# A change to a kernel

A Trainium2 kernel in raw Bass. Each change is traced through the code before it is run; then its result is given, and at the end why.

## The inputs

From the reference program:

~~~python
kernel_name = 'mk_cond_resid_d2_seqx_r2_8d4c5d'
~~~

The reference program's inputs, by name, type and shape:

~~~text
x: float32 [8, 1024, 512]
itok_BxS_0_999: int32 [8, 1024]
itok_BxS_0_4: int32 [8, 1024]
cond_512: float32 [8, 256]
cond_64: float32 [8, 64]
fside_Bx32_0: float32 [8, 32]
mask_BxS_ik0: int32 [8, 1024]
L0_cond_pw_g: float32 [500, 512]
L0_cond_pw_b: float32 [500, 512]
L0_cond_cp_g: float32 [5, 512]
L0_cond_cp_b: float32 [5, 512]
L0_cond_tm_g: float32 [5, 512]
L0_cond_tm_b: float32 [5, 512]
L0_cond_ms_g: float32 [3, 512]
L0_cond_ms_b: float32 [3, 512]
L0_cond_mem_W1: float32 [256, 512]
L0_cond_mem_b1: float32 [512]
L0_cond_mem_W2: float32 [512, 512]
L0_cond_mem_b2: float32 [512]
L0_cond_mem_g: float32 [512]
L0_cond_mem_be: float32 [512]
L0_cond_noi_W1: float32 [64, 512]
L0_cond_noi_b1: float32 [512]
L0_cond_noi_W2: float32 [512, 512]
L0_cond_noi_b2: float32 [512]
L0_cond_noi_g: float32 [512]
L0_cond_noi_be: float32 [512]
L0_cond_res_W1: float32 [32, 512]
L0_cond_res_b1: float32 [512]
L0_cond_res_W2: float32 [512, 512]
L0_cond_res_b2: float32 [512]
L0_cond_res_g: float32 [512]
L0_cond_res_be: float32 [512]
L0_cond_int_W1: float32 [3072, 512]
L0_cond_int_b1: float32 [512]
L0_cond_int_W2: float32 [512, 512]
L0_cond_int_b2: float32 [512]
L0_cond_int_g: float32 [512]
L0_cond_int_be: float32 [512]
L0_cond_aw: float32 [6]
L1_cond_weight: float32 [512, 512]
L1_cond_bias: float32 [512]
L1_cond_affine_w: float32 [512, 256]
L1_cond_affine_b: float32 [512]
~~~

## The kernel

This version passes the check below. Parts that the changes do not touch are left out, as marked.

~~~python
from contextlib import ExitStack
import concourse.bass as bass
from concourse import mybir
F32 = mybir.dt.float32
F32R = mybir.dt.float32r
I32 = mybir.dt.int32
U16 = mybir.dt.uint16
ALU = mybir.AluOpType
ACT = mybir.ActivationFunctionType
AX = mybir.AxisListType
P = 128
D = 512
C = D // P
BATCH, SEQ = 8, 1024
TOKENS = BATCH * SEQ
TILES = TOKENS // P
GROUP = 512
TPG = GROUP // P
GROUPS = TOKENS // GROUP
KINDS, SCALES = 5, 3
QUAD = 32
TROWS = 3 * QUAD
EPS = 1e-5
DEMOD_EPS = 1e-8
CLAMP = 256.0
GAIN = 1.0 / 16.0
MAGIC = 1597463007.0
COL_G, COL_BE, COL_B2, COL_BIAS, COL_AFFB, COL_B1 = range(6)
GBUF, GCBUF = 3, 1
def bank_uses():
    uses = [("rows", 0)] + [("gt", 0, c) for c in range(4)] + [("gs", 0, c) for c in range(3)]
    uses += [("h", 0, 0), ("gs", 0, 3), ("h", 0, 1), ("mlp_h",), ("h", 0, 2), ("h", 0, 3)]
    uses += [("mlp_c",), ("batch",), ("dsum",), ("rows", 1), ("dcoef",)] + [("gt", 1, c) for c in range(3)]
    for i in range(1, GROUPS):
        uses += [("gt", i, 3), ("gs", i, 0), ("gs", i, 1), ("var", i - 1), ("gs", i, 2), ("gs", i, 3)]
        if i + 1 < GROUPS:
            uses += [("rows", i + 1)] + [("gt", i + 1, c) for c in range(3)]
    return uses + [("var", GROUPS - 1), ("root", GROUPS - 1)]
def build(nc, x, x_turned, sel, idx_pw, idx_k, pw_table, cp_table, mlp_x, mem_w1, noi_res_w1, mlp_w2, mlp_rows, row_src,
          tab_src, int_w1, int_w2, cols_in, b2_row, aw, weight_t, affine_t, eye, sel_cmp, out):
    with ExitStack() as ctx:
        def sb(name, shape, dt=F32):
            return ctx.enter_context(nc.sbuf_tensor(name, shape, dt))
        def sem(name):
            return ctx.enter_context(nc.semaphore(name))
        wname = ("t", "s", "h", "x", "w2", "l1")
        rname = ("a", "b", "c")
        with ExitStack() as before:
            def early(name, shape):
                return before.enter_context(nc.sbuf_tensor(name, shape, F32))[:]
# ... lines 51 to 98 left out
        b2_in, row_raw = ug[:, 2, :], ug[:, 3, 0:3 * C * QUAD]
        tab_raw = {"t": tmp["b"][0:TROWS, 0, :], "s": tmp["b"][0:TROWS, 1, :]}
        aff_raw, gc_stage = early_hi["l1"][:, 0:2, :], {1: early_hi["l1"][:, 2, :], 2: early_hi["l1"][:, 3, :]}
        gb_stage = raw_w["l1"][:, 0:2, :]
# ... lines 103 to 114 left out
        pre = ctx.enter_context(nc.psum_tensor("pre", [P, C, GROUP], F32))
        uy = ctx.enter_context(nc.psum_tensor("uy", [P, 2, GROUP], F32))
        turn = ctx.enter_context(nc.psum_tensor("turn", [P, 2, GROUP], F32))
# ... lines 118 to 145 left out
        q_done, gate_done, h_hi, h_lo = sem("q_done"), sem("gate_done"), sem("h_hi"), sem("h_lo")
        halves_apart, halves_joined = sem("halves_apart"), sem("halves_joined")
        halves_turned = [sem(f"halves_turned_{j}") for j in range(TPG)]
        v_done, rows_hi, rows_ready, b_used = sem("v_done"), sem("rows_hi"), sem("rows_ready"), sem("b_used")
# ... lines 150 to 162 left out
        def after(eng, s, n):
            if n > 0:
                eng.wait_ge(s, n)
        def filled(eng, *use):
            eng.wait_ge(turn_filled, use_of[use] + 1)
            return turn[:, use_of[use] % 2, :]
        def u_use(i, o):
            return 8 * i + o - (C if i == GROUPS - 1 else 0)
        def y_use(i, o):
            return 8 * i + C + o + (C if i == GROUPS - 2 else 0)
        def y_place(i, o):
            return tmp["b"][:, o, :] if i == GROUPS - 2 else ug[:, o, :]
        def x1_ring(i):
            return "c" if i == GROUPS - 1 else "a"
        def last_read(use):
            k = use[0]
            if k in ("gt", "gs"):
                return (t_raw if k == "gt" else s_raw), use[1] * C + use[2] + 1
            if k == "h":
                return h_lo, use[1] * TPG + use[2] + 1
            if k in ("var", "rows"):
                return (var_read if k == "var" else v_done), use[1] + 1
            return {"mlp_h": (style_ready, 1), "mlp_c": (cT_ready, 3), "batch": (bias_ready, 1),
                    "dsum": (dsum_copied, 1), "dcoef": (dco_in, 1)}[k]
        def xt_tile(t):
            return x_stage[t] if t in x_stage else xt[:, t % 2, :]
        def xt_arrived(eng, t):
            if t in x_stage:
                eng.wait_ge(ld[f"x{t}"], 16)
            else:
                eng.wait_ge(xt_loaded[t % 2], 16 * (t // 2 + 1 - (t > 3)))
        def gb_slot(t):
            return t - (t > 3)
        def gb_tile(t):
            return gb_stage if t == 3 else gb[:, gb_slot(t) % GBUF]
        def gb_sem(t):
            return ld["gb3"] if t == 3 else gb_loaded[gb_slot(t) % GBUF]
        def gb_arrived(eng, t):
            eng.wait_ge(gb_sem(t), 16 if t == 3 else 16 * (gb_slot(t) // GBUF + 1))
        def gc_tile(t):
            return gc_stage[t] if t in gc_stage else gc[:, t % GCBUF, :]
        def gc_sem(t):
            return ld[f"gc{t}"] if t in gc_stage else gc_loaded[t % GCBUF]
        def gc_arrived(eng, t):
            eng.wait_ge(gc_sem(t), 16 if t < 3 else 16 * (t - 1))
        h_high = lo["c"][:].rearrange("p j (c t) -> p j c t", c=C)
        h_rest = hi["c"][:].rearrange("p j (c t) -> p j c t", c=C)
        def apart(t):
            return gb_tile(t)[:, 0, :].bitcast(U16)
        def turned(t):
            i, j = t // TPG, t % TPG
            place = whole["b"][:, 3 - j, :] if j < 2 or (j == 2 and i > 1) else tmp["c"][:, j, :]
            return place.bitcast(U16)
        def turn_landed(eng, t):
            eng.wait_ge(halves_turned[t % TPG], 16 * (t // TPG))
        def xT_arrived(eng, i, c):
            eng.wait_ge(xT_loaded[i % 2][c], 16 * (i // 2 + 1))
        flat = "p c d -> p (c d)"
        block = ctx.enter_context(nc.Block())
        @block.sync
        def _(sp):
            def put(name, place, source):
                sp.dma_start(place, source).then_inc(ld[name], 16)
            def square(w):
                return w.rearrange("(c p) d -> p c d", p=P)
            def w1_part(k):
                return square(int_w1[k * D:(k + 1) * D, :])
            def put_part(n, k, part):
                some = C // len(w_loaded[n])
                sp.dma_start(raw_w[n][:, part * some:(part + 1) * some, :], w1_part(k)[:, part * some:(part + 1) * some, :]).then_inc(
                    w_loaded[n][part], 16)
            def load_xt(t):
                if t > 3:
                    sp.wait_ge(a1_done, t - 3 if t < 6 else t - 1)
                sp.dma_start(xt_tile(t), x[t * P:(t + 1) * P, :]).then_inc(xt_loaded[t % 2], 16)
            def load_xT(i, c):
                if i > 1:
                    sp.wait_ge(out_stored[c], 16 * (i - 1))
                sp.dma_start(xT[:, i % 2, c, :], x_turned[c * P:(c + 1) * P, i * GROUP:(i + 1) * GROUP]).then_inc(
                    xT_loaded[i % 2][c], 16)
            def load_sel(i):
                after(sp, rows_ready, i)
                sp.dma_start(sel_in[:], sel[:, i * GROUP:(i + 1) * GROUP]).then_inc(sel_loaded, 16)
            def store(i, c):
                sp.wait_ge(y_done, i * C + c + 1)
                sp.dma_start(out[c * P:(c + 1) * P, i * GROUP:(i + 1) * GROUP], xT[:, i % 2, c, :]).then_inc(out_stored[c], 16)
            def turn_tile(t):
                i, j = t // TPG, t % TPG
                sp.wait_ge(halves_apart, t - TPG + 1)
                if j < 2 or (j == 2 and i > 1):
                    sp.wait_ge(pre_ready, i * C)
                else:
                    sp.wait_ge(u_ready, i * C)
                sp.dma_start_transpose(turned(t).rearrange("p (g k) -> p g k", k=P), apart(t)).then_inc(halves_turned[j], 16)
# ... lines 257 to 294 left out
            for i in range(GROUPS):
                if i + 1 < GROUPS:
# ... lines 297 to 317 left out
                    if i:
# ... lines 319 to 323 left out
                        turn_tile(f + 2)
                else:
                    turn_tile(i * TPG + 3)
            for i in (GROUPS - 2, GROUPS - 1):
# ... lines 328 to 332 left out
        def _(pool):
            nc.gpsimd.memset(half[:], -0.5).then_inc(half_set, 1)
            pool.wait_ge(half_set, 1)
            def gather_gb(t):
                if t > 3:
                    k = gb_slot(t) - GBUF
                    b = k + (k > 2)
                    if b < TPG:
                        pool.wait_ge(turn_filled, use_of["h", 0, b] + 1)
                    else:
                        turn_landed(pool, b)
                pool.indirect_dma_start(gb_tile(t).rearrange("p n d -> p (n d)"), None, pw_table,
                                        bass.IndirectOffsetOnAxis(pw_ids[:, t:t + 1], 0)).then_inc(gb_sem(t), 16)
            def gather_gc(t):
                if t > 2:
                    pool.wait_ge(q_done, 1 if t == 3 else t)
                pool.indirect_dma_start(gc_tile(t), None, cp_table,
                                        bass.IndirectOffsetOnAxis(k_ids[:, t:t + 1], 0)).then_inc(gc_sem(t), 16)
            def rstd_x(t):
                if t >= 4:
                    pool.wait_ge(a_done, t - 3)
                pool.wait_ge(x_var, t + 1)
                nc.gpsimd.tensor_tensor(stat[:, t % 4, 0:1], vex[:, t % 4, :], half[:], ALU.pow).then_inc(x_rstd, 1)
            def rstd_a(t):
                pool.wait_ge(a_var, t + 1)
                after(pool, gate_done, t - 1)
                nc.gpsimd.tensor_tensor(ra[:, t % 2, :], vea[:, t % 2, :], half[:], ALU.pow).then_inc(a_rstd, 1)
            def low_h_weights(c):
                pool.wait_ge(hi_done["h"], c + 1)
                nc.gpsimd.tensor_tensor(w_lo["h"][:, c, :], raw_w["h"][:, c, :], w_hi["h"][:, c, :].bitcast(F32),
                                        ALU.subtract).then_inc(lo_done["h"], 1)
# ... lines 364 to 398 left out
            for i in range(1, GROUPS):
                f = (i + 1) * TPG
                more = i + 1 < GROUPS
                gather_gb(f - 1)
                gather_gc(f - 1)
                rstd_a(f - 1)
                if more:
                    rstd_x(f)
                    gather_gb(f)
# ... lines 408 to 412 left out
                    gather_gc(f + 1)
                    rstd_a(f + 1)
                    gather_gc(f + 2)
                    rstd_x(f + 2)
                    rstd_x(f + 3)
                    rstd_a(f + 2)
            pool.wait_ge(var_read, GROUPS)
            nc.gpsimd.tensor_tensor(last_root, last_var, half[:].to_broadcast([P, TPG]), ALU.pow).then_inc(last_rstd, 1)
        @block.scalar
        def _(act):
            def put(name, place, source):
                act.dma_start(place, source).then_inc(ld[name], 16)
            def high(n, c, scale):
                act.wait_ge(w_loaded[n][c * len(w_loaded[n]) // C], 16)
                nc.scalar.activation(w_hi[n][:, c, :], raw_w[n][:, c, :], ACT.Copy, scale=scale).then_inc(hi_done[n], 1)
            def table_high(n):
                act.wait_ge(ld[f"tab_{n}"], 16)
                nc.scalar.activation(tab[n][:], tab_raw[n], ACT.Copy).then_inc(tab_hi[n], 1)
            def gate(t):
                act.wait_ge(q_done, t + 1)
                act.wait_ge(a_rstd, t + 1)
                nc.scalar.activation(gb_tile(t)[:, 1, :], gb_tile(t)[:, 0, :], ACT.Copy, scale=ra[:, t % 2, :]).then_inc(gate_done, 1)
            def split_t(i, c):
                act.wait_ge(t_raw, i * C + c + 1)
                nc.scalar.activation(hi["a"][:, c, :], tmp["a"][:, c, :], ACT.Copy).then_inc(t_hi, 1)
            def split_s(i, c):
                act.wait_ge(s_raw, i * C + c + 1)
                if i and c > 1 - (i > 1):
                    act.wait_ge(halves_joined, (i - 1) * TPG + 4 - c)
                nc.scalar.activation(hi["b"][:, c, :], tmp["b"][:, c, :], ACT.Copy).then_inc(s_hi, 1)
            def part_halves(t):
                act.wait_ge(gate_done, t + 1)
                nc.scalar.activation(apart(t).rearrange("p (s d) -> p s d", s=2), gb_tile(t)[:, 1, :].bitcast(U16).rearrange("p (d s) -> p s d", s=2),
                                     ACT.Copy).then_inc(halves_apart, 1)
            def join_halves(t):
                turn_landed(act, t)
                act.wait_ge(u_ready, t // TPG * C)
                nc.scalar.activation(whole["c"][:, t % TPG, :].bitcast(U16).rearrange("p (d s) -> p s d", s=2),
                                     turned(t).rearrange("p (s d) -> p s d", s=2), ACT.Copy).then_inc(halves_joined, 1)
            def split_h(i, j):
                if i == 0:
                    src = filled(act, "h", i, j)
                else:
                    act.wait_ge(halves_joined, (i - 1) * TPG + j + 1)
                    src = whole["c"][:, j, :]
                nc.scalar.activation(lo["c"][:, j, :], src, ACT.Copy).then_inc(h_hi, 1)
            def split_x(i, c):
                xT_arrived(act, i, c)
                act.wait_ge(s_used, i * C + c + 1)
                nc.scalar.activation(hi["b"][:, c, :], xT[:, i % 2, c, :], ACT.Copy).then_inc(x_hi, 1)
            def split_rows(i):
                act.wait_ge(v_done, i + 1)
                after(act, b_used, i)
                nc.scalar.activation(rows[:], sel_in[:].bitcast(F32), ACT.Copy).then_inc(rows_hi, 1)
            def hidden(i, o):
                act.wait_ge(pre_ready, i * C + o + 1)
                act.wait_ge(h_used, (i + 1) * C)
                nc.scalar.activation(tmp["c"][:, o, :], pre[:, o, :], ACT.Silu, bias=biasc[:, o, i // 2:i // 2 + 1]).then_inc(hid_raw, 1)
                act.wait_ge(hid_raw, i * C + o + 1)
                nc.scalar.activation(hi["c"][:, o, :], tmp["c"][:, o, :], ACT.Copy).then_inc(hid_hi, 1)
            def u_out(i, o):
                act.wait_ge(u_ready, i * C + o + 1)
                if o < 3:
                    after(act, root_ready, i)
                else:
                    act.wait_ge(sq_added, 3 * i + 1)
                nc.scalar.activation(sq[o], uy[:, u_use(i, o) % 2, :], ACT.Square, bias=b2c[:, 0, o:o + 1]).then_inc(sq_done, 1)
                after(act, y_done, min(i - 1, GROUPS - 3) * C + o + 1)
                nc.scalar.activation(ug[:, o, :], uy[:, o % 2, :], ACT.Identity, bias=b2c[:, 1, o:o + 1],
                                     scale=cols[:, COL_G, o:o + 1]).then_inc(uy_read, 1)
            def split_sum(i):
                act.wait_ge(sq_added, 3 * i + 3)
                nc.scalar.activation(sum_r[:, 0, :], sq0[:], ACT.Copy).then_inc(sum_hi, 1)
            def read_var(i):
                bank = filled(act, "var", i)
                nc.scalar.activation(sq[2], bank, ACT.Copy).then_inc(var_read, 1)
            def add_be(i, c):
                act.wait_ge(x_lo, i * C + c + 1)
                nc.scalar.activation(xT[:, i % 2, c, :], xT[:, i % 2, c, :], ACT.Identity, bias=cols[:, COL_BE, c:c + 1]).then_inc(xbe_done, 1)
            def split_x1(i, c):
                act.wait_ge(x1_raw, i * C + c + 1)
                if i + 1 < GROUPS:
                    act.wait_ge(t_used, (i + 1) * C + c + 1)
                else:
                    act.wait_ge(u_ready, GROUPS * C)
                nc.scalar.activation(hi[x1_ring(i)][:, c, :], xT[:, i % 2, c, :], ACT.Copy, scale=style[:, c, i // 2:i // 2 + 1]).then_inc(x1_hi, 1)
            def y_out(i, o):
                act.wait_ge(y_ready, i * C + o + 1)
                act.wait_ge(x1_raw, i * C + o + 1)
                if i == GROUPS - 2:
                    act.wait_ge(pre_ready, GROUPS * C)
                bank = pre[:, o, :] if i == GROUPS - 1 else uy[:, o % 2, :]
                nc.scalar.activation(y_place(i, o), bank, ACT.Identity, bias=cols[:, COL_BIAS, o:o + 1],
                                     scale=dcoef[:, o, i // 2:i // 2 + 1]).then_inc(uy_read, 1)
# ... lines 507 to 514 left out
            act.wait_ge(vmat_set, 1)
            nc.scalar.activation(vmat[:], tmp["a"][:, 0, 0:2], ACT.Copy).then_inc(vmat_ready, 1)
            act.wait_ge(aw_max, 1)
            nc.scalar.activation(soft[:, 1, :], soft[:, 0, :], ACT.Exp, bias=soft[:, 2, 0:1]).then_inc(aw_exp, 1)
# ... lines 519 to 530 left out
            high("s", 0, wsm[:, 5:6])
            split_s(0, 0)
            high("s", 1, wsm[:, 5:6])
            split_s(0, 1)
            gate(0)
            high("s", 2, wsm[:, 5:6])
            act.wait_ge(mlp1_mm, 1)
            nc.scalar.activation(mh[TROWS:P, :], uy[TROWS:P, 0, :], ACT.Copy).then_inc(mlp_act, 1)
            split_s(0, 2)
            split_h(0, 0)
            high("s", 3, wsm[:, 5:6])
            act.wait_ge(mlp1_add, 1)
            nc.scalar.activation(mh[0:TROWS, :], mh[0:TROWS, :], ACT.Silu).then_inc(mlp_act, 1)
            gate(1)
            split_s(0, 3)
            split_h(0, 1)
            gate(2)
            act.wait_ge(w_loaded["h"][0], 16)
            nc.scalar.activation(raw_w["h"], raw_w["h"], ACT.Copy, scale=wsm[:, 0:1]).then_inc(h_scaled, 1)
            act.wait_ge(h_scaled, 1)
            split_h(0, 2)
            for c in range(C):
                high("h", c, 1.0)
            gate(3)
            act.wait_ge(ld["row"], 16)
            nc.scalar.activation(row_hi, row_raw.rearrange("p (n c r) -> p n c r", n=3, c=C), ACT.Copy).then_inc(row_hi_done, 1)
            split_h(0, 3)
            split_x(0, 0)
            split_x(0, 1)
# ... lines 560 to 589 left out
            gate(5)
            part_halves(4)
            act.wait_ge(b2_ready, 1)
            filled(act, "dcoef")
            u_out(0, 0)
            split_t(1, 0)
            u_out(0, 1)
            part_halves(5)
            add_be(0, 0)
            split_t(1, 1)
            add_be(0, 1)
            u_out(0, 2)
            add_be(0, 2)
            add_be(0, 3)
            gate(6)
            part_halves(6)
            for i in range(1, GROUPS):
                n, more = i + 1, i + 1 < GROUPS
                t = i * TPG
                u_out(i - 1, 3)
                split_t(i, 2)
                join_halves(t)
                split_t(i, 3)
                split_sum(i - 1)
                split_s(i, 0)
                split_h(i, 0)
                join_halves(t + 1)
                split_h(i, 1)
                join_halves(t + 2)
                split_s(i, 1)
                read_var(i - 1)
                split_h(i, 2)
                gate(t + 3)
                part_halves(t + 3)
                split_s(i, 2)
                split_s(i, 3)
                join_halves(t + 3)
                split_h(i, 3)
                for c in range(C):
                    split_x1(i - 1, c)
                for c in range(C):
                    split_x(i, c)
                if more:
                    y_out(i - 1, 0)
                    y_out(i - 1, 1)
                    gate(n * TPG)
                    y_out(i - 1, 2)
                    part_halves(n * TPG)
                    gate(n * TPG + 1)
                    y_out(i - 1, 3)
                    part_halves(n * TPG + 1)
                for o in range(C):
                    hidden(i, o)
                if more:
                    split_rows(n)
                u_out(i, 0)
                if more:
                    split_t(n, 0)
                    gate(n * TPG + 2)
                u_out(i, 1)
                if more:
                    part_halves(n * TPG + 2)
                add_be(i, 0)
                if more:
                    split_t(n, 1)
                add_be(i, 1)
                u_out(i, 2)
                add_be(i, 2)
                add_be(i, 3)
            i = GROUPS - 1
            u_out(i, 3)
            y_out(i - 1, 0)
            y_out(i - 1, 1)
            split_x1(i, 0)
            split_x1(i, 1)
            y_out(i - 1, 2)
            split_x1(i, 2)
            y_out(i - 1, 3)
            split_x1(i, 3)
            for o in range(C):
                y_out(i, o)
        @block.vector
        def _(dve):
            steps = [0]
            def link(ins):
                steps[0] += 1
                ins.then_inc(step, 1)
                dve.wait_ge(step, steps[0])
            def low(n, c, scale):
                dve.wait_ge(hi_done[n], c + 1)
                nc.vector.scalar_tensor_tensor(out=w_lo[n][:, c, :], in0=raw_w[n][:, c, :], scalar=scale, in1=w_hi[n][:, c, :].bitcast(F32),
                                               op0=ALU.mult, op1=ALU.subtract).then_inc(lo_done[n], 1)
            def low_table(n):
                dve.wait_ge(tab_hi[n], 1)
                q = slice(QUAD, 2 * QUAD)
                nc.vector.tensor_tensor(tab[n][q, :], tab_raw[n][q, :], tab[n][q, :].bitcast(F32), ALU.subtract).then_inc(tab_ready[n], 1)
            def x_moment(t):
                xt_arrived(dve, t)
                link(nc.vector.bn_stats(raw6[:, 0, :], xt_tile(t)))
                link(nc.vector.bn_aggr(mvx[:, t % 4, :], raw6[:, 0, :]))
                nc.vector.tensor_scalar(vex[:, t % 4, :], mvx[:, t % 4, 1:2], EPS, None, ALU.add).then_inc(x_var, 1)
            def expand_stat(t):
                dve.wait_ge(x_rstd, t + 1)
                link(nc.vector.scalar_tensor_tensor(out=stat[:, t % 4, 1:2], in0=mvx[:, t % 4, 0:1], scalar=-1.0, in1=stat[:, t % 4, 0:1],
                                                    op0=ALU.mult, op1=ALU.mult))
                if t >= TPG:
                    dve.wait_ge(turn_filled, use_of["rows", t // TPG - 1] + 1)
                src = stat[:, t % 4, :].unsqueeze(1).unsqueeze(3).to_broadcast([P, 3, 4, 8])
                nc.vector.tensor_copy(expand[:, t % 4], src).then_inc(e_ready, 1)
            def first_norm(t):
                dve.wait_ge(x_rstd, t + 1)
                gb_arrived(dve, t)
                g, b = gb_tile(t)[:, 0, :], gb_tile(t)[:, 1, :]
                nc.vector.scalar_tensor_tensor(out=g, in0=xt_tile(t), scalar=mvx[:, t % 4, 0:1], in1=g,
                                               op0=ALU.subtract, op1=ALU.mult).then_inc(a1_done, 1)
                dve.wait_ge(a1_done, t + 1)
                nc.vector.scalar_tensor_tensor(out=g, in0=g, scalar=stat[:, t % 4, 0:1], in1=b,
                                               op0=ALU.mult, op1=ALU.add).then_inc(a_done, 1)
                dve.wait_ge(a_done, t + 1)
                link(nc.vector.bn_stats(raw6[:, 1, :], g))
                link(nc.vector.bn_aggr(mva[:, t % 2, :], raw6[:, 1, :]))
                after(dve, a_rstd, t - 1)
                nc.vector.tensor_scalar(vea[:, t % 2, :], mva[:, t % 2, 1:2], EPS, None, ALU.add).then_inc(a_var, 1)
            def second_norm(t):
                gc_arrived(dve, t)
                g = gb_tile(t)[:, 0, :]
                nc.vector.scalar_tensor_tensor(out=g, in0=g, scalar=mva[:, t % 2, 0:1], in1=gc_tile(t),
                                               op0=ALU.subtract, op1=ALU.mult).then_inc(q_done, 1)
            def pick_rows(i):
                bank = filled(dve, "rows", i)
                dve.wait_ge(sel_loaded, 16 * (i + 1))
                nc.vector.scalar_tensor_tensor(out=sel_in[:].bitcast(F32), in0=sel_in[:], scalar=cmp[:, 0:1], in1=bank[0:TROWS, :],
                                               op0=ALU.is_equal, op1=ALU.mult).then_inc(v_done, 1)
            def low_rows(i):
                dve.wait_ge(rows_hi, i + 1)
                q = slice(2 * QUAD, TROWS)
                nc.vector.tensor_tensor(rows[q, :], sel_in[q, :].bitcast(F32), rows[q, :].bitcast(F32), ALU.subtract).then_inc(rows_ready, 1)
            def make_t(i, c):
                bank = filled(dve, "gt", i, c)
                xT_arrived(dve, i, c)
                if i == 0:
                    dve.wait_ge(vmat_ready, 1)
                elif i == 1:
                    dve.wait_ge(t_used, C)
                else:
                    dve.wait_ge(y_ready, (i - 1) * C)
                nc.vector.tensor_tensor(tmp["a"][:, c, :], bank, xT[:, i % 2, c, :], ALU.mult).then_inc(t_raw, 1)
            def low_t(i, c):
                dve.wait_ge(t_hi, i * C + c + 1)
                nc.vector.tensor_tensor(lo["a"][:, c, :], tmp["a"][:, c, :], hi["a"][:, c, :].bitcast(F32), ALU.subtract).then_inc(t_lo, 1)
            def make_s(i, c):
                bank = filled(dve, "gs", i, c)
                xT_arrived(dve, i, c)
                after(dve, pre_ready, i * C)
                nc.vector.tensor_tensor(tmp["b"][:, c, :], bank, xT[:, i % 2, c, :], ALU.mult).then_inc(s_raw, 1)
            def low_s(i, c):
                dve.wait_ge(s_hi, i * C + c + 1)
                nc.vector.tensor_tensor(lo["b"][:, c, :], tmp["b"][:, c, :], hi["b"][:, c, :].bitcast(F32), ALU.subtract).then_inc(s_lo, 1)
            def low_h(i, j):
                src = filled(dve, "h", i, j) if i == 0 else whole["c"][:, j, :]
                dve.wait_ge(h_hi, i * TPG + j + 1)
                nc.vector.tensor_tensor(hi["c"][:, j, :], src, lo["c"][:, j, :].bitcast(F32), ALU.subtract).then_inc(h_lo, 1)
            def low_x(i, c):
                dve.wait_ge(x_hi, i * C + c + 1)
                nc.vector.tensor_tensor(lo["b"][:, c, :], xT[:, i % 2, c, :], hi["b"][:, c, :].bitcast(F32), ALU.subtract).then_inc(x_lo, 1)
            def low_hid(i, o):
                dve.wait_ge(hid_hi, i * C + o + 1)
                nc.vector.tensor_tensor(lo["c"][:, o, :], tmp["c"][:, o, :], hi["c"][:, o, :].bitcast(F32), ALU.subtract).then_inc(hid_lo, 1)
            def add_square(i, k):
                dve.wait_ge(sq_done, i * C + k + 1)
                after(dve, sq_added, 3 * i + k - 1)
                if k < 3:
                    nc.vector.tensor_tensor(sq0[:], sq0[:], sq[k], ALU.add).then_inc(sq_added, 1)
                else:
                    nc.vector.scalar_tensor_tensor(out=sq0[:], in0=sq[k], scalar=C * EPS, in1=sq0[:],
                                                   op0=ALU.add, op1=ALU.add).then_inc(sq_added, 1)
            def low_sum(i):
                dve.wait_ge(sum_hi, i + 1)
                nc.vector.tensor_tensor(sum_r[:, 1, :], sq0[:], sum_r[:, 0, :].bitcast(F32), ALU.subtract).then_inc(sum_lo, 1)
            def inverse_root(v, y, h, chain, done):
                chain(nc.vector.tensor_scalar(y.bitcast(I32), v.bitcast(I32), -0.5, MAGIC, ALU.mult, ALU.add))
                chain(nc.vector.tensor_tensor(h, y, y, ALU.mult))
                chain(nc.vector.tensor_tensor(h, v, h, ALU.mult))
                chain(nc.vector.scalar_tensor_tensor(out=h, in0=h, scalar=-10.0 / 3.0, in1=h, op0=ALU.add, op1=ALU.mult))
                chain(nc.vector.scalar_tensor_tensor(out=y, in0=h, scalar=5.0, in1=y, op0=ALU.add, op1=ALU.mult))
                chain(nc.vector.tensor_tensor(h, y, y, ALU.mult))
                chain(nc.vector.scalar_tensor_tensor(out=h, in0=h, scalar=-27.0 / 1024.0, in1=v, op0=ALU.mult, op1=ALU.mult))
                nc.vector.scalar_tensor_tensor(out=y, in0=h, scalar=9.0 / 16.0, in1=y, op0=ALU.add, op1=ALU.mult).then_inc(done, 1)
            root_steps = [0]
            def find_root(i):
                def chain(ins):
                    root_steps[0] += 1
                    ins.then_inc(root_step, 1)
                    dve.wait_ge(root_step, root_steps[0])
                dve.wait_ge(var_read, i + 1)
                inverse_root(sq[2], root[:], sq0[:], chain, root_ready)
            def make_x1(i, c):
                dve.wait_ge(uy_read, u_use(i, c) + 1)
                if i + 1 < GROUPS:
                    dve.wait_ge(root_ready, i + 1)
                    rstd = root[:]
                else:
                    rstd = filled(dve, "root", i)
                link(nc.vector.tensor_tensor(ug[:, c, :], ug[:, c, :], rstd, ALU.mult))
                dve.wait_ge(xbe_done, i * C + c + 1)
                nc.vector.tensor_tensor(xT[:, i % 2, c, :], ug[:, c, :], xT[:, i % 2, c, :], ALU.add).then_inc(x1_raw, 1)
            def low_x1(i, c):
                dve.wait_ge(x1_hi, i * C + c + 1)
                nc.vector.scalar_tensor_tensor(out=lo[x1_ring(i)][:, c, :], in0=xT[:, i % 2, c, :], scalar=style[:, c, i // 2:i // 2 + 1],
                                               in1=hi[x1_ring(i)][:, c, :].bitcast(F32), op0=ALU.mult, op1=ALU.subtract).then_inc(x1_lo, 1)
            def all_x1(i):
                make_x1(i, 0)
                make_x1(i, 1)
                low_x1(i, 0)
                make_x1(i, 2)
                low_x1(i, 1)
                make_x1(i, 3)
                low_x1(i, 2)
                low_x1(i, 3)
            def finish(i, o):
                dve.wait_ge(uy_read, y_use(i, o) + 1)
                place = y_place(i, o)
                link(nc.vector.tensor_scalar(place, place, CLAMP, -CLAMP, ALU.min, ALU.max))
                nc.vector.tensor_tensor(xT[:, i % 2, o, :], place, xT[:, i % 2, o, :], ALU.add).then_inc(y_done, 1)
            nc.vector.memset(tmp["a"][:, 0, 0:2], 1.0 / D).then_inc(vmat_set, 1)
            link(nc.vector.memset(stat[:, :, 2:3], 1.0))
            link(nc.vector.memset(stat[:, :, 3:4], 0.0))
# ... lines 817 to 865 left out
            low("s", 2, wsm[:, 5:6])
            low_s(0, 2)
            first_norm(2)
            make_s(0, 3)
            low("s", 3, wsm[:, 5:6])
            low_s(0, 3)
            second_norm(2)
            bank = filled(dve, "mlp_h").rearrange("p (c r) -> p c r", c=C)
            nc.vector.tensor_copy(mhT, bank[:, :, 0:TROWS]).then_inc(mlp_hT, 1)
# ... lines 875 to 879 left out
            first_norm(3)
            second_norm(3)
            low_h(0, 2)
            low_h(0, 3)
# ... lines 884 to 920 left out
            first_norm(4)
            second_norm(4)
            dve.wait_ge(table_mm, 1)
            dve.wait_ge(low_copied, 1)
# ... lines 925 to 931 left out
            first_norm(5)
            second_norm(5)
            x_moment(6)
            x_moment(7)
# ... lines 936 to 951 left out
            low_rows(1)
            bank = filled(dve, "dcoef")
            nc.vector.tensor_scalar(small[:, 1], bank[:, 0:C * QUAD].rearrange("p (c r) -> p c r", c=C)[:, :, 0:BATCH], DEMOD_EPS, None,
                                    ALU.add).then_inc(dco_in, 1)
            make_t(1, 0)
            low("l1", 0, 1.0)
            low_t(1, 0)
            low("l1", 1, 1.0)
            add_square(0, 1)
            make_t(1, 1)
            low("l1", 2, 1.0)
            low_t(1, 1)
            first_norm(6)
            second_norm(6)
            add_square(0, 2)
            make_t(1, 2)
            low("l1", 3, 1.0)
            for i in range(1, GROUPS):
                n, more = i + 1, i + 1 < GROUPS
                f = n * TPG
                low_t(i, 2)
                add_square(i - 1, 3)
                make_t(i, 3)
                make_s(i, 0)
                low_sum(i - 1)
                low_t(i, 3)
                low_s(i, 0)
                first_norm(f - 1)
                low_h(i, 0)
                low_h(i, 1)
                make_s(i, 1)
                second_norm(f - 1)
                low_s(i, 1)
                low_h(i, 2)
                make_s(i, 2)
                make_s(i, 3)
                if i == 1:
                    dve.wait_ge(dco_in, 1)
                    inverse_root(small[:, 1], dcoef[:], small[:, 0], link, dco_ready)
                    dve.wait_ge(dco_ready, 1)
                low_s(i, 2)
                low_s(i, 3)
                if more:
                    x_moment(f)
                find_root(i - 1)
                low_h(i, 3)
                all_x1(i - 1)
                for c in range(C):
                    low_x(i, c)
                if more:
                    x_moment(f + 1)
                    expand_stat(f)
                    expand_stat(f + 1)
                    first_norm(f)
                    finish(i - 1, 0)
                    second_norm(f)
                    first_norm(f + 1)
                    finish(i - 1, 1)
                    second_norm(f + 1)
                    x_moment(f + 2)
                    finish(i - 1, 2)
                    x_moment(f + 3)
                    expand_stat(f + 2)
# ... lines 1015 to 1019 left out
                low_hid(i, 2)
                if more:
                    pick_rows(n)
                low_hid(i, 3)
                if more:
                    low_rows(n)
                    second_norm(f + 2)
                    make_t(n, 0)
                    low_t(n, 0)
                add_square(i, 1)
                if more:
                    make_t(n, 1)
                    low_t(n, 1)
                add_square(i, 2)
                if more:
                    make_t(n, 2)
            i = GROUPS - 1
# ... lines 1037 to 1050 left out
        def _(pe):
            place = [0]
            def fill(*use):
                k = place[0]
                assert uses[k] == use, (uses[k], use)
                place[0] += 1
                if k >= 2:
                    pe.wait_ge(*last_read(uses[k - 2]))
                return turn[:, k % 2, :]
            def transposes(bank, src, rows_in, width):
                for c in range(C):
                    last = pe.transpose(bank[:, c * width:c * width + rows_in], src[:, c * P:(c + 1) * P], ident[0:rows_in, 0:rows_in])
                last.then_inc(turn_filled, 1)
            def rows_in(i):
                bank = fill("rows", i)
                for j in range(TPG):
                    pe.wait_ge(e_ready, i * TPG + j + 1)
                    src = expand[:, j].rearrange("p q s k -> p (q s k)")
                    last = pe.transpose(bank[0:TROWS, j * P:(j + 1) * P], src, ident)
                last.then_inc(turn_filled, 1)
            def gain(which, i, c):
                bank = fill("g" + which, i, c)
                pe.wait_ge(rows_ready, i + 1)
                if i == 0:
                    pe.wait_ge(tab_ready[which], 1)
                pe.matmul(bank, tab[which][:, c * P:(c + 1) * P], rows[:], start=True, stop=True).then_inc(turn_filled, 1)
            def turn_h(i, j):
                bank = fill("h", i, j)
                t = i * TPG + j
                pe.wait_ge(gate_done, t + 1)
                transposes(bank, gb_tile(t)[:, 1, :], P, P)
            def variance(i):
                bank = fill("var", i)
                pe.wait_ge(sum_lo, i + 1)
                pe.matmul(bank, vmat[:, 0:1].to_broadcast([P, P]), sum_r[:, 0, :], start=True, stop=False)
                pe.matmul(bank, vmat[:, 0:1].to_broadcast([P, P]), sum_r[:, 1, :], start=False, stop=True).then_inc(turn_filled, 1)
# ... lines 1087 to 1102 left out
            def unit_t(i, c):
                by_chunk("t", i, c, hi["a"][:, c, :], lo["a"][:, c, :], t_hi, i * C + c + 1, t_lo, i * C + c + 1, t_used, first=c == 0)
            def unit_s(i, c):
                by_chunk("s", i, c, hi["b"][:, c, :], lo["b"][:, c, :], s_hi, i * C + c + 1, s_lo, i * C + c + 1, s_used)
            def unit_h(i, c):
                by_chunk("h", i, c, h_high[:, :, c, :], h_rest[:, :, c, :], h_hi, (i + 1) * TPG, h_lo, (i + 1) * TPG, h_used)
            def offsets(i):
                for o in range(C):
                    last = pe.matmul(pre[:, o, :], tab["b"][:, o * P:(o + 1) * P], rows[:], start=False, stop=False)
                last.then_inc(b_used, 1)
            def first_offsets():
                pe.wait_ge(tab_ready["b"], 1)
                for o in range(C):
                    last = pe.matmul(pre[:, o, :], tab["b"][:, o * P:(o + 1) * P], rows[:], start=False, stop=o < 2)
                    if o < 2:
                        last.then_inc(pre_ready, 1)
                last.then_inc(b_used, 1)
            def unit_x(i, o):
                if i == 0 and o == 0:
                    pe.wait_ge(lo_done["x"], 1)
                cut = slice(o * P, (o + 1) * P)
                for c in range(C):
                    pe.wait_ge(x_lo, i * C + c + 1)
                    pe.matmul(pre[:, o, :], w_hi["x"][:, c, cut], hi["b"][:, c, :], start=False, stop=False)
                    pe.matmul(pre[:, o, :], w_lo["x"][:, c, cut], hi["b"][:, c, :], start=False, stop=False)
                    last = pe.matmul(pre[:, o, :], w_hi["x"][:, c, cut], lo["b"][:, c, :], start=False, stop=c == C - 1 and (i > 0 or o > 1))
                if i or o > 1:
                    last.then_inc(pre_ready, 1)
            def uy_bank(k):
                if k < 2:
                    pe.wait_ge(*((batch_copied, 1), (tab_ready["b"], 1))[k])
                else:
                    pe.wait_ge(uy_read, k - 1)
                return uy[:, k % 2, :]
            def unit_u(i, o):
                if i == 0 and o == 0:
                    pe.wait_ge(lo_done["w2"], C)
                cut = slice(o * P, (o + 1) * P)
                bank = uy_bank(u_use(i, o))
                for c in range(C):
                    pe.wait_ge(hid_hi, i * C + c + 1)
                    pe.matmul(bank, w_hi["w2"][:, c, cut], hi["c"][:, c, :], start=c == 0, stop=False)
                    pe.matmul(bank, w_lo["w2"][:, c, cut], hi["c"][:, c, :], start=False, stop=False)
                    pe.wait_ge(hid_lo, i * C + c + 1)
                    last = pe.matmul(bank, w_hi["w2"][:, c, cut], lo["c"][:, c, :], start=False, stop=c == C - 1)
                last.then_inc(u_ready, 1)
            def unit_y(i, o):
                if i == 0 and o == 0:
                    pe.wait_ge(lo_done["l1"], C)
                cut = slice(o * P, (o + 1) * P)
                bank = uy_bank(y_use(i, o))
                for c in range(C):
                    pe.wait_ge(x1_hi, i * C + c + 1)
                    pe.matmul(bank, w_hi["l1"][:, c, cut], hi["a"][:, c, :], start=c == 0, stop=False)
                    pe.matmul(bank, w_lo["l1"][:, c, cut], hi["a"][:, c, :], start=False, stop=False)
                    pe.wait_ge(x1_lo, i * C + c + 1)
                    last = pe.matmul(bank, w_hi["l1"][:, c, cut], lo["a"][:, c, :], start=False, stop=c == C - 1)
                last.then_inc(y_ready, 1)
            def last_variance():
                bank = fill("var", GROUPS - 1)
                pe.wait_ge(sq_added, 3 * GROUPS)
                for j in range(TPG):
                    last = pe.matmul(bank[:, j:j + 1], sq0[:, j * P:(j + 1) * P], vmat[:, 0:1].bitcast(F32), start=True, stop=True)
                last.then_inc(turn_filled, 1)
            def spread_root():
                bank = fill("root", GROUPS - 1)
                pe.wait_ge(last_scaled, 1)
                pe.matmul(bank, vmat[:, 0:1].bitcast(F32).to_broadcast([P, P]), last_diag.rearrange("p j t -> p (j t)"),
                          start=True, stop=True).then_inc(turn_filled, 1)
# ... lines 1172 to 1185 left out
            def mlp_first():
                pe.wait_ge(ld["mx"], 16)
                pe.wait_ge(ld["w1"], 48)
                for m, (k, w, last_one) in enumerate(((0, w1_in[:, 0, :], False), (2, w1_in[:, 2, :], True), (3, w1_in[:, 2, :], True),
                                                      (0, aff_raw[:, 0, :], False))):
                    pe.matmul(uy[QUAD * m:QUAD * (m + 1), 0, :], mx[:, k, :], w, start=True, stop=last_one)
                pe.matmul(uy[0:QUAD, 0, :], mx[:, 1, :], w1_in[:, 1, :], start=False, stop=True)
                pe.matmul(uy[TROWS:P, 0, :], mx[:, 1, :], aff_raw[:, 1, :], start=False, stop=True).then_inc(mlp1_mm, 1)
            def mlp_second():
                pe.wait_ge(mlp_hT, 1)
                for m in range(3):
                    pe.wait_ge(ld[f"m{m}"], 16)
                for c in range(C):
                    for m in range(3):
                        quad = slice(QUAD * m, QUAD * (m + 1))
                        last = pe.matmul(uy[quad, 0, :], mhT[:, c, quad], m_in[m][:, c, :], start=c == 0, stop=c == C - 1)
                last.then_inc(mlp2_mm, 1)
            def offset_table():
                pe.wait_ge(row_lo_done, 1)
                names = "tsh"
                for k, n in enumerate(names):
                    for c in range(C):
                        pe.matmul(uy[0:2 * QUAD, 1, :], row_split[:, k, c, :], w_hi[n][:, c, :], start=k == 0 and c == 0, stop=False)
                        last = pe.matmul(uy[0:2 * QUAD, 1, :], row_split[:, k, c, :], w_lo[n][:, c, :], start=False,
                                         stop=k == 2 and c == C - 1)
                last.then_inc(table_mm, 1)
            def batch_rows():
                pe.wait_ge(cT_ready, 3)
                each = (("m", wm_in), ("n", wn_in), ("r", wr_in))
                for n, _ in each:
                    pe.wait_ge(ld[f"w_{n}"], 16)
                for c in range(C):
                    for m, (_, w) in enumerate(each):
                        quad = slice(QUAD * m, QUAD * (m + 1))
                        last = pe.matmul(uy[quad, 0, :], mhT[:, c, quad], w[:, c, :], start=c == 0, stop=c == C - 1)
                last.then_inc(batch_mm, 1)
            def batch_cols():
                bank = fill("batch")
                pe.wait_ge(batch_copied, 1)
                for o in range(C):
                    last = pe.matmul(bank[:, o * QUAD:(o + 1) * QUAD], mh[0:TROWS, o * P:(o + 1) * P], fold[0:TROWS, :], start=True, stop=True)
                last.then_inc(turn_filled, 1)
            def demod_rows():
                bank = fill("dsum")
                pe.wait_ge(l1_sq, 1)
                pe.wait_ge(style_ready, 2)
                for c in range(C):
                    last = pe.matmul(bank[QUAD * c:QUAD * (c + 1), :], sstyle[:, c, :], squares[:, c, :], start=True, stop=True)
                last.then_inc(turn_filled, 1)
            def demod_cols():
                bank = fill("dcoef")
                pe.wait_ge(dsum_copied, 1)
                for o in range(C):
                    last = pe.matmul(bank[:, o * QUAD:(o + 1) * QUAD], mh[:, o * P:(o + 1) * P], fold, start=True, stop=True)
                last.then_inc(turn_filled, 1)
            pe.wait_ge(ld["eyes"], 16)
            rows_in(0)
            for c in range(3):
                gain("t", 0, c)
            unit_t(0, 0)
            gain("t", 0, 3)
            unit_t(0, 1)
            gain("s", 0, 0)
            gain("s", 0, 1)
            unit_t(0, 2)
            gain("s", 0, 2)
            unit_t(0, 3)
            mlp_first()
            turn_h(0, 0)
            unit_s(0, 0)
            unit_s(0, 1)
            gain("s", 0, 3)
            turn_h(0, 1)
            unit_s(0, 2)
# ... lines 1260 to 1266 left out
            for c in range(3):
                unit_h(0, c)
            bank = fill("mlp_c")
            pe.wait_ge(c_ready, 1)
            transposes(bank, mh[0:TROWS, :], TROWS, TROWS)
            unit_h(0, 3)
            batch_rows()
            offset_table()
            unit_x(0, 0)
            batch_cols()
            unit_x(0, 1)
            first_offsets()
            unit_x(0, 2)
            demod_rows()
            unit_x(0, 3)
            rows_in(1)
            demod_cols()
            for o in range(C):
                unit_u(0, o)
                if o < 3:
                    gain("t", 1, o)
            for i in range(1, GROUPS):
                n, more = i + 1, i + 1 < GROUPS
                unit_t(i, 0)
                gain("t", i, 3)
                gain("s", i, 0)
                unit_t(i, 1)
                unit_t(i, 2)
                gain("s", i, 1)
                variance(i - 1)
                unit_t(i, 3)
                gain("s", i, 2)
                gain("s", i, 3)
                for c in range(C):
                    unit_s(i, c)
                offsets(i)
                for c in range(C):
                    unit_h(i, c)
                if more:
                    for o in range(C):
                        unit_y(i - 1, o)
                for o in range(C):
                    unit_x(i, o)
                if more:
                    rows_in(n)
                for o in range(C):
                    unit_u(i, o)
                    if more and o < 3:
                        gain("t", n, o)
            i = GROUPS - 1
            unit_y(i - 1, 0)
            last_variance()
            unit_y(i - 1, 1)
            spread_root()
            unit_y(i - 1, 2)
            unit_y(i - 1, 3)
            pe.wait_ge(hid_raw, GROUPS * C)
            last_y((0, 1, 2))
            last_y((3,))
def kernel(**inputs):
# ... lines 1327 to 1332 left out
    def by_tile(ids):
        return ids.reshape(TILES, P).T
    def by_feature(row):
        return row.reshape(C, P).T
# ... lines 1337 to 1361 left out
    arrays = {
# ... lines 1363 to 1380 left out
        "eye": np.concatenate([np.eye(P, dtype=f32), np.tile(np.eye(QUAD, dtype=f32), (C, 1))], 1), "sel_cmp": cmp,
# ... lines 1382 to 1384 left out
    args = [nc.dram_tensor(k, v.shape, mybir.dt.from_np(v.dtype), kind="ExternalInput").ap() for k, v in arrays.items()]
    args.append(nc.dram_tensor("out_turned", (D, TOKENS), F32, kind="ExternalOutput").ap())
# ... lines 1387 to 1390 left out
~~~

## The check

Each version is built for the chip and then run in the instruction-level simulator with its race detector on. The run must end, and the outputs must be finite and agree with the reference within bounds. A version can fail by a data race, a semaphore race, a deadlock, NaN or inf, wrong values, a read of memory that it has not written, or a refusal by the build. The simulator fills memory that was never written with NaN and refuses most reads of bytes that still belong to an earlier tile. The race detector takes semaphore waits and drains, with what follows from them, as order. Queue order serves between TensorE's matmuls and transposes, except in the row-tile case below; on another engine it does not order a compute instruction's write after an earlier compute instruction's read, whatever the distance. It also counts as data races, when nothing orders them, two engines on one PSUM bank and 32-partition quadrant, reads included; two matmuls from different row tiles of one tiling mode into one bank and quadrant; and two Pool instructions in which different Q7 cores both read or both write the same 16 partitions, the cores being counted from each operand's start partition. A wait on an engine's compute instruction covers its earlier compute instructions. Most reads of SBUF or PSUM bytes last written under another tensor's name are refused, padding included.

## Change 1, to the kernel above

~~~diff
--- before.py
+++ after.py
@@ -211,7 +211,7 @@
             return gb_tile(t)[:, 0, :].bitcast(U16)
         def turned(t):
             i, j = t // TPG, t % TPG
-            place = whole["b"][:, 3 - j, :] if j < 2 or (j == 2 and i > 1) else tmp["c"][:, j, :]
+            place = whole["b"][:, j + 1, :] if j < 2 or (j == 2 and i > 1) else tmp["c"][:, j, :]
             return place.bitcast(U16)
         def turn_landed(eng, t):
             eng.wait_ge(halves_turned[t % TPG], 16 * (t // TPG))
@@ -437,8 +437,8 @@
                 nc.scalar.activation(hi["a"][:, c, :], tmp["a"][:, c, :], ACT.Copy).then_inc(t_hi, 1)
             def split_s(i, c):
                 act.wait_ge(s_raw, i * C + c + 1)
-                if i and c > 1 - (i > 1):
-                    act.wait_ge(halves_joined, (i - 1) * TPG + 4 - c)
+                if i and 0 < c < 3 + (i > 1):
+                    act.wait_ge(halves_joined, (i - 1) * TPG + c)
                 nc.scalar.activation(hi["b"][:, c, :], tmp["b"][:, c, :], ACT.Copy).then_inc(s_hi, 1)
             def part_halves(t):
                 act.wait_ge(gate_done, t + 1)
@@ -614,14 +614,14 @@
                 split_s(i, 0)
                 split_h(i, 0)
                 join_halves(t + 1)
+                split_s(i, 1)
+                read_var(i - 1)
                 split_h(i, 1)
                 join_halves(t + 2)
-                split_s(i, 1)
-                read_var(i - 1)
-                split_h(i, 2)
+                split_s(i, 2)
                 gate(t + 3)
                 part_halves(t + 3)
-                split_s(i, 2)
+                split_h(i, 2)
                 split_s(i, 3)
                 join_halves(t + 3)
                 split_h(i, 3)
@@ -633,6 +633,8 @@
                     y_out(i - 1, 0)
                     y_out(i - 1, 1)
                     gate(n * TPG)
+                add_be(i, 0)
+                if more:
                     y_out(i - 1, 2)
                     part_halves(n * TPG)
                     gate(n * TPG + 1)
@@ -640,6 +642,8 @@
                     part_halves(n * TPG + 1)
                 for o in range(C):
                     hidden(i, o)
+                    if o < 3:
+                        add_be(i, o + 1)
                 if more:
                     split_rows(n)
                 u_out(i, 0)
@@ -649,13 +653,8 @@
                 u_out(i, 1)
                 if more:
                     part_halves(n * TPG + 2)
-                add_be(i, 0)
-                if more:
                     split_t(n, 1)
-                add_be(i, 1)
                 u_out(i, 2)
-                add_be(i, 2)
-                add_be(i, 3)
             i = GROUPS - 1
             u_out(i, 3)
             y_out(i - 1, 0)
@@ -976,15 +975,15 @@
                 low_sum(i - 1)
                 low_t(i, 3)
                 low_s(i, 0)
+                make_s(i, 1)
                 first_norm(f - 1)
+                low_s(i, 1)
                 low_h(i, 0)
+                make_s(i, 2)
+                second_norm(f - 1)
                 low_h(i, 1)
-                make_s(i, 1)
-                second_norm(f - 1)
-                low_s(i, 1)
+                make_s(i, 3)
                 low_h(i, 2)
-                make_s(i, 2)
-                make_s(i, 3)
                 if i == 1:
                     dve.wait_ge(dco_in, 1)
                     inverse_root(small[:, 1], dcoef[:], small[:, 0], link, dco_ready)
@@ -1291,11 +1290,11 @@
                 gain("t", i, 3)
                 gain("s", i, 0)
                 unit_t(i, 1)
+                gain("s", i, 1)
                 unit_t(i, 2)
-                gain("s", i, 1)
                 variance(i - 1)
+                gain("s", i, 2)
                 unit_t(i, 3)
-                gain("s", i, 2)
                 gain("s", i, 3)
                 for c in range(C):
                     unit_s(i, c)
~~~

### Trace

1. The hunks, in order.
 - `turned`: slot of `whole["b"]` goes from `3 - j` to `j + 1`.
 - `split_s`: the guarded `c` values and the `halves_joined` count change.
 - ACT group loop: `split_s(i,1)` and `read_var` move ahead of `split_h(i,1)`; `split_s(i,2)` moves ahead of `gate(t+3)`; `split_h(i,2)` moves after `part_halves`.
 - ACT tail: `add_be(i,0)` moves between the `y_out` calls, `add_be(i,1..3)` into the `hidden` loop; the later four calls go (`xT`, `xbe_done`).
 - DVE: `make_s`, `low_s`, `low_h` and the norms interleave differently.
 - PE: `gain("s",i,1)` comes before `unit_t(i,2)`, `gain("s",i,2)` before `unit_t(i,3)` (two `turn` banks).

2. Slot map. For i=1, j=0,1 land in slots 1,2 and j=2,3 in `tmp["c"]`. For i=2 and the last group, j=0,1,2 land in 1,2,3. The new guard `0 < c < 3 + (i > 1)` covers c=1,2 at i=1 and c=1,2,3 later, with count `(i - 1) * TPG + c`. At i=2, c=3 waits for 7: the joins of group 1 (4) plus j=0,1,2. Slot c holds j=c-1, so each count names the right join. Slot 3 at i=1 receives no transpose and needs no guard.

3. Can a transpose land on a slot still being read? `turn_tile` waits `pre_ready, i * C`; its predicate matches `turned`. At i=1 that is 4, reached when `unit_x(0,3)` and its predecessors have finished reading `hi["b"]`. The PE chain also covers `low_x`, through `x_lo`. The definition of `whole` and lines 884 to 951 are left out, so a further early tenant of slot 1 at i=1 cannot be excluded; slot 1 was formerly used only from i=2. No printed line names one.

4. Is the join's read finished before `split_s` overwrites? ACT runs `join(t)`, `join(t+1)`, `split_s(i,1)`, then `join(t+2)`, `split_s(i,2)`, later `split_s(i,3)`. Each explicit `halves_joined` wait concerns an earlier ACT instruction, so it orders the write and cannot deadlock.

5. PE bank order. `uses` is gt3, gs0, gs1, var, gs2, gs3; the new calls give the same sequence, so the assertion holds. Waits in `fill` at i=1: gs1 needs `t_raw` 8, var needs `s_raw` 5, gs2 needs `s_raw` 6, gs3 needs `var_read` 1. Both the overwrite of a bank and its collision with a reader are closed by these waits on the second-last use.

6. Does the earlier gs1 block `unit_t(i,2)` forever? `t_raw` 8 is `make_t(1,3)`, preceded on DVE by `low_t(1,2)` and `add_square(0,3)`. Those need `split_t(1,2)` and `u_out(0,3)`, which open the ACT loop. `make_t(1,3)` needs bank gt3, issued before `unit_t(1,1)`, and `t_used` 4 from group 0. For i=2 it needs `y_ready` 4, from `unit_y(0,·)` in the previous trip. No cycle.

7. Variance and gs2. `low_sum` needs `split_sum`, which precedes `split_s(i,0)` on ACT. gs2 needs `make_s(i,1)`, now right after `low_s(i,0)`, whose `s_hi` comes from `split_s(i,0)`. Then ACT's `split_s(i,1)` gets `s_raw` and `read_var` follows; gs3 is released, and `make_s(i,3)` with it.

8. DVE against ACT in the middle. `low_s(i,1)` needs `split_s(i,1)`; `low_h(i,0)` needs `split_h(i,0)`; `make_s(i,2)` needs gs2. Next, `second_norm(f-1)` feeds `gate(t+3)`, and `low_h(i,1)` needs `split_h(i,1)`, ahead of that gate. `low_h(i,2)` needs `split_h(i,2)`, after the gate whose norm DVE has already issued. `split_s(i,3)` needs `make_s(i,3)`, before `low_h(i,2)`. Could SP hold `join(t+1)` behind a wait on a norm? `low_s(i,1)` follows `first_norm(f-1)`, as the old `low_h(i,1)` did, and `second_norm` followed that join before. No new cycle appears; SP lines 297 to 323 are left out.

9. Overwrites by moved writes. `make_s` waits `pre_ready, i * C`, covering the earlier `tmp["b"]` readers through `s_lo` and PE. `split_h` and `low_h` touch `lo["c"]`, `hi["c"]` after joins that waited `u_ready`. `read_var` writes `sq[2]` after `split_sum` saw `sq_added` 3i and after its own `filled` wait for the variance matmuls, so its readers are done.

10. `add_be`. It waits `x_lo`, which follows `split_x`, and DVE's `make_t` and `make_s` reads are earlier DVE work covered by that wait. Here `x_lo` supplies the semaphore for the same-engine dependence of `add_be` on `split_x`. `low_x(i,0)` follows `all_x1(i-1)`, fed by `split_x1` already issued, so `add_be(i,0)` cannot stall, including when `more` is false. `xbe_done` still counts 4i+1 to 4i+4 in order; `finish(i-1,·)` touches the other `xT` parity. `split_t(n,1)` stays under `if more`.

11. Values are formed by the same instructions on the same operands. The riskiest new access is the transpose into slot 1 at i=1, closed by `sp.wait_ge(pre_ready, i * C)` and, on reuse, by the `halves_joined` wait. The unseen early lines leave some doubt; the forecast is that the version passes.

Verdict before the run: it passes the check (chance of passing: 81 in 100).

### Result

The version passed the check.

## Why change 1 passed

A near version deadlocked:

~~~text
DeadlockException: Deadlock detected!
simulate(): machine quiescent with 11 timeline(s) still parked — deadlock:
  Core 0: ACT waits for an instruction of its own.
  Core 0: ACT is stuck at I-1929 (Activation, kernel.py:442): halves_joined (Sem214) is 6 and must be >= 7. ACT I-1936 (Activation, kernel.py:450) would add 1, but comes 4 instructions after this wait, on the same engine; 53 more instructions would add to it.
  Core 0: PL is stuck at I-842 (TensorTensor, kernel.py:355): x_var (Sem202) is 12 and must be >= 13. DVE I-4747 (TensorScalarPtr, kernel.py:689) would add 1, but comes 13 instructions after I-4721, where DVE is stuck; 51 more instructions would add to it.
[cut]
~~~

From that version to this one:

~~~diff
--- before.py
+++ after.py
@@ -212,5 +212,5 @@
         def turned(t):
             i, j = t // TPG, t % TPG
-            place = whole["b"][:, 3 - j, :] if j < 2 or (j == 2 and i > 1) else tmp["c"][:, j, :]
+            place = whole["b"][:, j + 1, :] if j < 2 or (j == 2 and i > 1) else tmp["c"][:, j, :]
             return place.bitcast(U16)
         def turn_landed(eng, t):
@@ -438,6 +438,6 @@
             def split_s(i, c):
                 act.wait_ge(s_raw, i * C + c + 1)
-                if i and c > 1 - (i > 1):
-                    act.wait_ge(halves_joined, (i - 1) * TPG + 4 - c)
+                if i and 0 < c < 3 + (i > 1):
+                    act.wait_ge(halves_joined, (i - 1) * TPG + c)
                 nc.scalar.activation(hi["b"][:, c, :], tmp["b"][:, c, :], ACT.Copy).then_inc(s_hi, 1)
             def part_halves(t):
~~~

The place most likely to break is the new spot of `split_s(i, 1)` on ACT: after `join_halves(t + 1)` but before `join_halves(t + 2)`. It overwrites slot 1 of `hi["b"]`, so it must wait until the turned tile there has been joined, and that join must come earlier on the same queue.

With `j + 1`, slot c holds tile j = c - 1, and the wait is `(i - 1) * TPG + c`. At i=2, c=1 waits for 5 with 6 joins issued; c=2 waits for 6 with 7 issued; c=3 waits for 7 with 7 issued.

The near version keeps `3 - j` and `(i - 1) * TPG + 4 - c`. At i=2, c=1 that is 7, while only 4 + 2 = 6 joins precede it. The message shows this: `halves_joined` is 6 and must be >= 7, and the increment comes 4 instructions later on the same engine. At i=1 its guard skips c=1. The parked DVE is likely at `low_s(2, 1)`; the message does not name its wait.

Before change 1, `split_s(i, 1)` stood after `join_halves(t + 2)`, so 7 had been issued. The deciding rule comes from code and message: a wait placed ahead of its own increment on an in-order queue never ends.

The trace in hindsight. The forecast was right. Steps 2 and 4 decided it: the counts 5, 6 and 7 at i=2 match the joins j=0, 1, 2, and each of these stands earlier on ACT. The other numbers recount too: `t_raw` 8, `s_raw` 5 and 6, `var_read` 1, `pre_ready` 4, `y_ready` 4. Step 3 left open an early tenant of slot 1 in left-out lines, and step 8 rested partly on left-out SP lines. The pass settles both for the checker; neither is run on a chip. Step 11 named the transpose into slot 1 as the riskiest access; the near version shows the tighter point was the wait of `split_s(i, 1)`, which step 4 had closed.

To carry over. When a change moves a guarded overwrite ahead of a join on the same queue, recompute the guard's count from the slot map for the first and second trips. Check that the increment it needs is issued earlier on that engine.
